# Two modulated layers: retention, selective scan, and two mixture-of-experts feed-forward blocks

A Trainium2 kernel in Tile, and a series of changes to it. Each change is traced through the code, then its result is given.

The kernel keeps all 16 sequences of 256 tokens in the SBUF tiles `X[b]` and runs two layers over them. Layer 0 applies chunked retention in groups of four sequences, then a feed-forward block in which each of eight experts selects 64 tokens of each sequence through `max` and `match_replace`. Layer 1 takes two sequences per step: `front` projects and forms the step sizes, `scan` runs 16 state recurrences on VectorE and sums them into `ya`, and `back` gates, projects and normalises; a top-two expert block follows. TensorE writes PSUM pools whose slots rotate by tag, and ScalarE or VectorE read those slots out. The framework derives the semaphore waits between conflicting accesses, and the slot releases, from the recorded reads and writes.

## The inputs

The reference program's inputs, by name, type and shape:

~~~text
L0_attn_x: float32 [16, 256, 128]
L0_attn_Wq: float32 [128, 128]
L0_attn_Wk: float32 [128, 128]
L0_attn_Wv: float32 [128, 128]
L0_attn_Wo: float32 [128, 128]
L0_attn_gn_weight: float32 [128]
L0_attn_gn_bias: float32 [128]
L0_ffn_gate_w: float32 [128, 8]
L0_ffn_w1: float32 [8, 128, 512]
L0_ffn_w2: float32 [8, 512, 128]
L0_c: float32 [16, 128]
L0_wmod: float32 [128, 768]
L1_attn_W_in: float32 [552, 128]
L1_attn_W_dt: float32 [256, 8]
L1_attn_b_dt: float32 [256]
L1_attn_A_log: float32 [256, 16]
L1_attn_D: float32 [256]
L1_attn_conv_w: float32 [256, 1, 4]
L1_attn_conv_b: float32 [256]
L1_attn_W_out: float32 [128, 256]
L1_attn_ln_g: float32 [128]
L1_attn_ln_b: float32 [128]
L1_ffn_rms_weight: float32 [128]
L1_ffn_gate_w: float32 [8, 128]
L1_ffn_w1: float32 [8, 448, 128]
L1_ffn_w2: float32 [8, 128, 448]
L1_ffn_w3: float32 [8, 448, 128]
L1_c: float32 [16, 128]
L1_wmod: float32 [128, 768]
~~~

## The kernel

This version passes the check below.

~~~python
import math
from contextlib import ExitStack
import numpy as np
import concourse.bass as bass
import concourse.tile as tile
from concourse import mybir
from concourse._compat import with_exitstack
F32 = mybir.dt.float32
AF = mybir.ActivationFunctionType
ALU = mybir.AluOpType
AX = mybir.AxisListType
PSUM = bass.MemoryType.PSUM
P = 128
B, L, D = 16, 256, 128
NCH = L // P
H0, DH = 8, 16
E, CAP, HF = 8, 64, 512
DI, DS, DR, DC = 256, 16, 8, 4
FI, FC, NFC = 448, 112, 4
NB = B // 2
T = 2 * L
PK0 = dict(wq=(0, 128), wk=(128, 256), wv=(256, 384), wo=(384, 512), gn=(512, 514), gate=(514, 522), c=(522, 554))
PK1 = dict(xs=(0, 256), z=(256, 512), bc=(512, 640), dt=(640, 648), wo=(648, 904), bdt=(904, 906),
           alog=(906, 938), dd=(938, 940), cw=(940, 948), cb=(948, 950), rms=(950, 951), gate=(951, 959))
C0 = dict(dec=(0, 1024), kdec=(1024, 1152), qdec=(1152, 1280), bd=(1280, 1408), gmean=(1408, 1536),
          iota=(1536, 1600), even=(1600, 1601), odd=(1601, 1602))
C1 = dict(ident=(0, 128), rmean=(128, 256), sel8=(256, 1280))
def _constants():
    p = np.arange(P)
    head = p // DH
    lin = np.linspace(math.log(1.0 / 32.0), math.log(1.0 / 512.0), H0)
    gam = (1.0 - np.exp(lin).astype(np.float32)).astype(np.float32).astype(np.float64)
    diff = p[None, :] - p[:, None]
    dec = np.where(diff >= 0, gam[:, None, None] ** np.maximum(diff, 0)[None], 0.0)
    c0 = np.zeros((P, 1602), np.float32)
    c0[:, 0:1024] = dec.transpose(1, 0, 2).reshape(P, 1024)
    c0[:, 1024:1152] = gam[head][None, :] ** (P - 1 - p)[:, None]
    c0[:, 1152:1280] = gam[head][:, None] ** (p + 1)[None, :]
    same = (head[:, None] == head[None, :]).astype(np.float32)
    c0[:, 1280:1408] = same
    c0[:, 1408:1536] = same / DH
    c0[:, 1536:1600] = np.arange(1, CAP + 1)[None, :]
    c0[:, 1600] = head % 2 == 0
    c0[:, 1601] = head % 2 == 1
    c1 = np.zeros((P, 1280), np.float32)
    c1[:, 0:128] = np.eye(P)
    c1[:, 128:256] = 1.0 / D
    for k in range(8):
        c1[p % 32 == k, 256 + k * P : 256 + (k + 1) * P] = 1.0
    sel16 = np.zeros((B, B, P), np.float32)
    sel16[np.arange(B), np.arange(B), :] = 1.0
    return c0, c1, sel16.reshape(B, B * P)
@with_exitstack
def adaln_two_layers(ctx: ExitStack, tc: tile.TileContext, a: dict, out: bass.AP):
    nc = tc.nc
    pp = ctx.enter_context(tc.tile_pool(name="pp", bufs=1))
    sm = ctx.enter_context(tc.tile_pool(name="sm", bufs=3))
    def fixed(pool, shape, name):
        return pool.tile(shape, F32, tag=name, name=name)
    X = [fixed(pp, [P, NCH, D], f"x{b}") for b in range(B)]
    xsrc = a["x"].rearrange("(b c p) d -> b p c d", c=NCH, p=P)
    c1 = fixed(pp, [P, 1280], "c1")
    pk0 = fixed(pp, [P, 554], "pk0")
    for b in range(4):
        nc.sync.dma_start(X[b], xsrc[b])
    nc.scalar.dma_start(pk0, a["pk0"])
    nc.scalar.dma_start(c1, a["c1"])
    ident = c1[:, 0:128]
    rmean = c1[:, 128:256]
    sel8 = c1[:, 256:1280].rearrange("p (k m) -> p k m", k=8)
    eps = fixed(pp, [P, 3], "eps")
    nc.gpsimd.memset(eps[:, 0:1], 1e-5)
    nc.gpsimd.memset(eps[:, 1:2], 1e-6)
    nc.gpsimd.memset(eps[:, 2:3], 1.0)
    eps5, eps6, one1 = eps[:, 0:1], eps[:, 1:2], eps[:, 2:3]
    def w0(k):
        return pk0[:, PK0[k][0] : PK0[k][1]]
    mods = [fixed(pp, [P, 4, B], f"mods{l}") for l in range(2)]
    grow = [fixed(pp, [B, 2, D], f"grow{l}") for l in range(2)]
    with tc.tile_pool(name="su", bufs=1) as su, tc.tile_pool(name="sups", bufs=2, space=PSUM) as sups:
        wmod = [fixed(su, [P, 6 * D], f"wmod{l}") for l in range(2)]
        for l in range(2):
            nc.gpsimd.dma_start(wmod[l], a[f"wmod{l}"])
        sc = fixed(su, [P, 2, B], "sc")
        nc.scalar.activation(sc.rearrange("p l b -> p (l b)"), w0("c"), AF.Silu)
        for l in range(2):
            pm = sups.tile([P, 4, B], F32, tag="pm", name=f"pm{l}")
            for i, j in enumerate((0, 1, 3, 4)):
                nc.tensor.matmul(pm[:, i, :], wmod[l][:, j * D : (j + 1) * D], sc[:, l, :], start=True, stop=True)
            for i in range(4):
                if i % 2 == 0:
                    nc.vector.tensor_copy(mods[l][:, i, :], pm[:, i, :])
                else:
                    nc.vector.tensor_scalar(mods[l][:, i, :], pm[:, i, :], 1.0, None, ALU.add)
            pg = sups.tile([B, 2, D], F32, tag="pg", name=f"pg{l}")
            for i, j in enumerate((2, 5)):
                nc.tensor.matmul(pg[:, i, :], sc[:, l, :], wmod[l][:, j * D : (j + 1) * D], start=True, stop=True)
            g = su.tile([B, 2, D], F32, tag="g", name=f"g{l}")
            sg = su.tile([B, 2, D], F32, tag="sg", name=f"sg{l}")
            ab = su.tile([B, 2, D], F32, tag="ab", name=f"ab{l}")
            nc.vector.tensor_copy(g, pg)
            nc.vector.tensor_scalar(sg, g, 0.0, 2.0, ALU.is_ge, ALU.mult)
            nc.vector.scalar_tensor_tensor(ab, g, -1.0, g, ALU.mult, ALU.max)
            nc.vector.tensor_scalar(ab, ab, 0.25, None, ALU.max)
            nc.vector.scalar_tensor_tensor(grow[l], sg, -1.0, ab, ALU.add, ALU.mult)
    def row_tables(rows, tabs, selp, psp):
        for b in range(B):
            n = rows.shape[1]
            pt = psp.tile([P, 512], F32, tag="w", name=f"pt{b}")
            nc.tensor.matmul(pt[:, :n], selp[:, b * P : (b + 1) * P], rows, start=True, stop=True)
            nc.any.tensor_copy(tabs[b], pt[:, :n])
    def ln_stats(srcs):
        n = len(srcs)
        st = sm.tile([P, n, 6], F32, tag=f"st{n}", name="st")
        mv = sm.tile([P, n, 2], F32, tag=f"mv{n}", name="mv")
        sd = sm.tile([P, n], F32, tag=f"sd{n}", name="sd")
        rs = sm.tile([P, n], F32, tag=f"rs{n}", name="rs")
        for i, s in enumerate(srcs):
            nc.vector.bn_stats(st[:, i, :], s)
        for i in range(n):
            nc.vector.bn_aggr(mv[:, i, :], st[:, i, :])
        nc.scalar.activation(sd, mv[:, :, 1], AF.Sqrt, bias=eps5)
        nc.vector.reciprocal(rs, sd)
        return mv, rs
    def ln_apply(o, s, mv, rs, i):
        nc.vector.tensor_scalar(o, s, mv[:, i, 0:1], rs[:, i : i + 1], ALU.subtract, ALU.mult)
    def modulate(o, s, l, which, b):
        nc.scalar.activation(
            o, s, AF.Identity,
            bias=mods[l][:, 2 * which, b : b + 1], scale=mods[l][:, 2 * which + 1, b : b + 1],
        )
    def both(tab, n=NCH):
        return tab.unsqueeze(1).to_broadcast([P, n, D])
    with tc.tile_pool(name="p0", bufs=1) as p0:
        c0 = fixed(p0, [P, 1602], "c0")
        nc.scalar.dma_start(c0, a["c0"])
        sel16 = fixed(p0, [B, B * P], "sel16")
        nc.scalar.dma_start(sel16, a["sel16"])
        for b in range(4, B):
            nc.sync.dma_start(X[b], xsrc[b])
        fw1 = fixed(p0, [P, E, HF], "fw1")
        fw2 = fixed(p0, [P, E, 4, D], "fw2")
        nc.sync.dma_start(fw1, a["fw1"].rearrange("p (e h) -> p e h", e=E))
        nc.sync.dma_start(fw2, a["fw2"].rearrange("p (e h c) -> p e h c", e=E, h=4))
        def k0(k):
            return c0[:, C0[k][0] : C0[k][1]]
        dec = k0("dec").rearrange("p (j n) -> p j n", j=4)
        even, odd = k0("even"), k0("odd")
        XN = [fixed(p0, [P, NCH, D], f"xn{b}") for b in range(B)]
        tab0 = [fixed(p0, [P, 2 * D], f"tab0_{b}") for b in range(B)]
        wveo = fixed(p0, [P, 2, D], "wveo")
        nc.gpsimd.memset(wveo, 0.0)
        wv4 = w0("wv").rearrange("p (j q e) -> p j q e", q=2, e=DH)
        for par in range(2):
            nc.gpsimd.tensor_copy(
                wveo[:, par, :].rearrange("p (j q e) -> p j q e", q=2, e=DH)[:, :, par, :], wv4[:, :, par, :]
            )
        slot_tok = fixed(p0, [P, NCH, B, E], "slot_tok")
        p_tok = fixed(p0, [P, NCH, B, E], "p_tok")
        with tc.tile_pool(name="at", bufs=2) as at, tc.tile_pool(name="yt", bufs=8) as ytp, tc.tile_pool(
            name="ps_sc", bufs=4, space=PSUM
        ) as ps_sc, tc.tile_pool(name="ps_w", bufs=3, space=PSUM) as ps_w, tc.tile_pool(
            name="ps_g", bufs=1, space=PSUM
        ) as ps_g:
            gs = ps_g.tile([P, NCH, B, E], F32, tag="gs", name="gs")
            row_tables(grow[0].rearrange("b i d -> b (i d)"), tab0, sel16, ps_w)
            def transposed(xn, l, which, b, name):
                pt = ps_w.tile([P, 512], F32, tag="w", name=f"ptr_{name}{b}")
                for ch in range(NCH):
                    nc.tensor.transpose(pt[:, ch * P : (ch + 1) * P], xn[:, ch, :], ident)
                hT = at.tile([P, L], F32, tag="hT", name=f"hT_{name}{b}")
                modulate(hT, pt[:, :L], l, which, b)
                return hT
            yTs, gst = {}, {}
            def attention(g):
                bs = range(4 * g, 4 * g + 4)
                mv, rs = ln_stats([X[b][:, ch, :] for b in bs for ch in range(NCH)])
                gst[g] = sm.tile([P, 4, 2], F32, tag="gst", name=f"gst{g}")
                for i, b in enumerate(bs):
                    xn = at.tile([P, NCH, D], F32, tag="xna", name=f"xna{b}")
                    for ch in range(NCH):
                        ln_apply(xn[:, ch, :], X[b][:, ch, :], mv, rs, NCH * i + ch)
                    hT = transposed(xn, 0, 0, b, "a")
                    pqk = ps_w.tile([P, 2, L], F32, tag="w", name=f"pqk{b}")
                    nc.tensor.matmul(pqk[:, 0, :], w0("wq"), hT, start=True, stop=True)
                    nc.tensor.matmul(pqk[:, 1, :], w0("wk"), hT, start=True, stop=True)
                    q = at.tile([P, L], F32, tag="q", name=f"q{b}")
                    ke = at.tile([P, L], F32, tag="ke", name=f"ke{b}")
                    ko = at.tile([P, L], F32, tag="ko", name=f"ko{b}")
                    nc.scalar.copy(q, pqk[:, 0, :])
                    nc.vector.tensor_scalar(ke, pqk[:, 1, :], even, None, ALU.mult)
                    nc.scalar.activation(ko, pqk[:, 1, :], AF.Copy, scale=odd)
                    qd = at.tile([P, P], F32, tag="qd", name=f"qd{b}")
                    nc.gpsimd.tensor_tensor(qd, q[:, P:L], k0("qdec"), ALU.mult)
                    pv = ps_w.tile([P, NCH, 2 * D], F32, tag="w", name=f"pv{b}")
                    for ch in range(NCH):
                        nc.tensor.matmul(
                            pv[:, ch, :], hT[:, ch * P : (ch + 1) * P], wveo.rearrange("p q d -> p (q d)"),
                            start=True, stop=True,
                        )
                    v = at.tile([P, NCH, 2 * D], F32, tag="v", name=f"v{b}")
                    nc.scalar.copy(v, pv)
                    pk = ps_w.tile([P, 512], F32, tag="w", name=f"pk{b}")
                    nc.tensor.matmul(pk[:, 0:P], hT[:, 0:P], w0("wk"), start=True, stop=True)
                    kd = at.tile([P, D], F32, tag="kd", name=f"kd{b}")
                    nc.vector.tensor_tensor(kd, pk[:, 0:P], k0("kdec"), ALU.mult)
                    pst = ps_w.tile([P, 512], F32, tag="w", name=f"pst{b}")
                    nc.tensor.matmul(pst[:, 0:D], kd, v[:, 0, 0:D], start=True, stop=False)
                    nc.tensor.matmul(pst[:, 0:D], kd, v[:, 0, D : 2 * D], start=False, stop=True)
                    S = at.tile([P, D], F32, tag="S", name=f"S{b}")
                    nc.vector.tensor_tensor(S, pst[:, 0:D], k0("bd"), ALU.mult)
                    pr = []
                    for j in range(4):
                        psj = ps_sc.tile([P, NCH, 2, P], F32, tag="sc", name=f"sc{b}_{j}")
                        r = slice(32 * j, 32 * j + 32)
                        for ch in range(NCH):
                            cs = slice(ch * P, (ch + 1) * P)
                            for par, kk in enumerate((ke, ko)):
                                nc.tensor.matmul(psj[:, ch, par, :], kk[r, cs], q[r, cs], start=True, stop=True)
                        prj = at.tile([P, NCH, 2, P], F32, tag=f"pr{j}", name=f"pr{b}_{j}")
                        nc.vector.tensor_tensor(
                            prj.rearrange("p c q t -> p c (q t)"), psj.rearrange("p c q t -> p c (q t)"),
                            dec[:, j, :].unsqueeze(1).to_broadcast([P, NCH, 2 * P]), ALU.mult,
                        )
                        pr.append(prj)
                    py = ps_w.tile([P, 512], F32, tag="w", name=f"py{b}")
                    for ch in range(NCH):
                        cs = slice(ch * P, (ch + 1) * P)
                        if ch > 0:
                            nc.tensor.matmul(py[:, cs], S, qd, start=True, stop=False, skip_group_check=True)
                        for par in range(2):
                            for j in range(4):
                                r = slice(32 * j, 32 * j + 32)
                                nc.tensor.matmul(
                                    py[r, cs], v[:, ch, par * D + 32 * j : par * D + 32 * j + 32], pr[j][:, ch, par, :],
                                    start=(par == 0 and ch == 0), stop=(par == 1), skip_group_check=True,
                                )
                    yT = ytp.tile([P, L], F32, tag="yT", name=f"yT{b}")
                    nc.scalar.copy(yT, py[:, :L])
                    yTs[b] = yT
                    st = sm.tile([P, 6], F32, tag="yst", name=f"yst{b}")
                    nc.vector.bn_stats(st, yT)
                    nc.vector.bn_aggr(gst[g][:, i, :], st)
            def finish_attention(g):
                bs = range(4 * g, 4 * g + 4)
                mv = gst[g]
                m4 = sm.tile([P, 4], F32, tag="m4", name=f"m4_{g}")
                nc.vector.tensor_copy(m4, mv[:, :, 0])
                pm = ps_w.tile([P, 512], F32, tag="w", name=f"pgm{g}")
                nc.tensor.matmul(pm[:, 0:4], k0("gmean"), m4, start=True, stop=True)
                gm = sm.tile([P, 4], F32, tag="gm", name=f"gm{g}")
                nc.vector.tensor_copy(gm, pm[:, 0:4])
                dm = sm.tile([P, 4], F32, tag="dm", name=f"dm{g}")
                nc.vector.tensor_tensor(dm, m4, gm, ALU.subtract)
                nc.vector.tensor_tensor(dm, dm, dm, ALU.mult)
                nc.vector.tensor_tensor(dm, dm, mv[:, :, 1], ALU.add)
                pv = ps_w.tile([P, 512], F32, tag="w", name=f"pgv{g}")
                nc.tensor.matmul(pv[:, 0:4], k0("gmean"), dm, start=True, stop=True)
                sd = sm.tile([P, 4], F32, tag="gsd", name=f"gsd{g}")
                nc.scalar.activation(sd, pv[:, 0:4], AF.Sqrt, bias=eps5)
                rs = sm.tile([P, 4], F32, tag="grs", name=f"grs{g}")
                nc.vector.reciprocal(rs, sd)
                gw, gb = pk0[:, 512:513], pk0[:, 513:514]
                scl = sm.tile([P, 4], F32, tag="gscl", name=f"gscl{g}")
                nc.vector.tensor_scalar(scl, rs, gw, None, ALU.mult)
                for i, b in enumerate(bs):
                    yn = at.tile([P, L], F32, tag="yn", name=f"yn{b}")
                    nc.vector.tensor_scalar(yn, yTs[b], gm[:, i : i + 1], scl[:, i : i + 1], ALU.subtract, ALU.mult)
                    nc.gpsimd.tensor_scalar(yn, yn, gb, None, ALU.add)
                    po = ps_w.tile([P, NCH, D], F32, tag="w", name=f"po{b}")
                    for ch in range(NCH):
                        nc.tensor.matmul(po[:, ch, :], yn[:, ch * P : (ch + 1) * P], w0("wo"), start=True, stop=True)
                    t = at.tile([P, NCH, D], F32, tag="res", name=f"res{b}")
                    nc.vector.tensor_tensor(t, po, both(tab0[b][:, 0:D]), ALU.mult)
                    nc.gpsimd.tensor_tensor(X[b], X[b], t, ALU.add)
            def gate(g):
                bs = range(4 * g, 4 * g + 4)
                mv, rs = ln_stats([X[b][:, ch, :] for b in bs for ch in range(NCH)])
                for i, b in enumerate(bs):
                    for ch in range(NCH):
                        ln_apply(XN[b][:, ch, :], X[b][:, ch, :], mv, rs, NCH * i + ch)
                    hT = transposed(XN[b], 0, 1, b, "f")
                    for ch in range(NCH):
                        nc.tensor.matmul(
                            gs[:, ch, b, :], hT[:, ch * P : (ch + 1) * P], w0("gate"), start=True, stop=True
                        )
            attention(0)
            for g in range(4):
                if g < 3:
                    attention(g + 1)
                finish_attention(g)
                gate(g)
            g3 = gs.rearrange("p c b e -> p (c b) e")
            p3 = p_tok.rearrange("p c b e -> p (c b) e")
            N = NCH * B
            mx = sm.tile([P, N], F32, tag="gmx", name="gmx")
            nc.vector.tensor_reduce(mx, g3, AX.X, ALU.max)
            nc.vector.tensor_tensor(p3, g3, mx.unsqueeze(2).to_broadcast([P, N, E]), ALU.subtract)
            nc.scalar.activation(p3, p3, AF.Exp)
            nc.vector.tensor_reduce(mx, p3, AX.X, ALU.add)
            nc.vector.reciprocal(mx, mx)
            nc.vector.tensor_tensor(p3, p3, mx.unsqueeze(2).to_broadcast([P, N, E]), ALU.mult)
            pT = ps_w.tile([P, 512], F32, tag="w", name="pT")
            for ch in range(NCH):
                nc.tensor.transpose(pT[:, ch * P : (ch + 1) * P], p_tok[:, ch].rearrange("p b e -> p (b e)"), ident)
            wk = [at.tile([P, L], F32, tag=f"wk{i}", name=f"wk{i}", bufs=1) for i in range(2)]
            nc.vector.tensor_copy(wk[0], pT[:, :L])
            for r in range(CAP // 8):
                m8 = sm.tile([P, 8], F32, tag="m8", name=f"m8_{r}")
                nc.vector.max(m8, wk[r % 2])
                nc.vector.match_replace(wk[(r + 1) % 2], m8, wk[r % 2], -1.0)
            taken = at.tile([P, L], F32, tag="taken", name="taken", bufs=1)
            ones = at.tile([P, L], F32, tag="ones", name="ones", bufs=1)
            slot = at.tile([P, L], F32, tag="slot", name="slot", bufs=1)
            nc.gpsimd.memset(ones, 1.0)
            nc.vector.tensor_scalar(taken, wk[(CAP // 8) % 2], 0.0, None, ALU.is_lt)
            nc.vector.tensor_tensor_scan(slot, ones, taken, 0.0, ALU.mult, ALU.add)
            nc.vector.tensor_tensor(slot, slot, taken, ALU.mult)
            psl = ps_w.tile([P, 512], F32, tag="w", name="psl")
            for ch in range(NCH):
                nc.tensor.transpose(psl[:, ch * P : (ch + 1) * P], slot[:, ch * P : (ch + 1) * P], ident)
            nc.vector.tensor_copy(slot_tok.rearrange("p c b e -> p (c b e)"), psl[:, :L])
        with tc.tile_pool(name="ff", bufs=2) as ff, tc.tile_pool(name="fgt", bufs=6) as fgt, tc.tile_pool(
            name="ps_f", bufs=8, space=PSUM
        ) as ps_f:
            iota = k0("iota").unsqueeze(1).to_broadcast([P, E, CAP])
            def gather(q):
                xin = ff.tile([P, E, 4, CAP], F32, tag="xin", name=f"xin{q}")
                gts = []
                for bi in range(4):
                    b = 4 * q + bi
                    px = ps_f.tile([P, 512], F32, tag="f", name=f"px{b}")
                    gt = fgt.tile([P, 4, NCH, P], F32, tag="gt", name=f"gt{b}")
                    gsel = []
                    for ch in range(NCH):
                        gg = ff.tile([P, E, CAP], F32, tag=f"gg{ch}", name=f"gg{b}_{ch}")
                        nc.vector.tensor_tensor(
                            gg, slot_tok[:, ch, b, :].unsqueeze(2).to_broadcast([P, E, CAP]), iota, ALU.is_equal
                        )
                        gsel.append(gg)
                    for ch in range(NCH):
                        nc.tensor.matmul(
                            px, XN[b][:, ch, :], gsel[ch].rearrange("p e l -> p (e l)"),
                            start=(ch == 0), stop=(ch == NCH - 1),
                        )
                    modulate(xin[:, :, bi, :], px.rearrange("p (e l) -> p e l", e=E), 0, 1, b)
                    for ch in range(NCH):
                        gp = ff.tile([P, E, CAP], F32, tag=f"gp{ch}", name=f"gp{b}_{ch}")
                        nc.gpsimd.tensor_tensor(
                            gp, gsel[ch], p_tok[:, ch, b, :].unsqueeze(2).to_broadcast([P, E, CAP]), ALU.mult
                        )
                        pg = ps_f.tile([P, 4, P], F32, tag="f", name=f"pgt{b}_{ch}")
                        for ep in range(4):
                            nc.tensor.transpose(
                                pg[:, ep, :], gp[:, 2 * ep : 2 * ep + 2, :].rearrange("p e l -> p (e l)"), ident
                            )
                        nc.vector.tensor_copy(gt[:, :, ch, :], pg)
                    gts.append(gt)
                return xin, gts
            def experts(q, xin):
                ysb = ff.tile([P, 4, 4, D], F32, tag="ysb", name=f"ysb{q}", bufs=1)
                for ep in range(4):
                    hs = []
                    for e2 in range(2):
                        e = 2 * ep + e2
                        hg = ff.tile([P, 4, 4 * CAP], F32, tag=f"hg{e2}", name=f"hg{q}_{e}")
                        for hp in range(2):
                            ph = ps_f.tile([P, 2, 4 * CAP], F32, tag="f", name=f"ph{q}_{e}_{hp}")
                            for hh in range(2):
                                hc = 2 * hp + hh
                                nc.tensor.matmul(
                                    ph[:, hh, :], fw1[:, e, hc * P : (hc + 1) * P],
                                    xin[:, e].rearrange("p b l -> p (b l)"), start=True, stop=True,
                                )
                            nc.scalar.activation(hg[:, 2 * hp : 2 * hp + 2, :], ph, AF.Gelu)
                        hs.append(hg)
                    py = ps_f.tile([P, 4, D], F32, tag="f", name=f"pye{q}_{ep}")
                    for bi in range(4):
                        for hc in range(4):
                            for e2 in range(2):
                                nc.tensor.matmul(
                                    py[e2 * CAP : (e2 + 1) * CAP, bi, :], hs[e2][:, hc, bi * CAP : (bi + 1) * CAP],
                                    fw2[:, 2 * ep + e2, hc, :], start=(hc == 0), stop=(hc == 3),
                                )
                    nc.vector.tensor_copy(ysb[:, :, ep, :], py)
                return ysb
            def scatter(q, ysb, gts):
                for bi in range(4):
                    b = 4 * q + bi
                    po = ps_f.tile([P, NCH, D], F32, tag="f", name=f"pos{b}")
                    for ch in range(NCH):
                        for ep in range(4):
                            nc.tensor.matmul(
                                po[:, ch, :], gts[bi][:, ep, ch, :], ysb[:, bi, ep, :], start=(ep == 0), stop=(ep == 3)
                            )
                    t = ff.tile([P, NCH, D], F32, tag="fres", name=f"fres{b}")
                    nc.vector.tensor_tensor(t, po, both(tab0[b][:, D : 2 * D]), ALU.mult)
                    nc.gpsimd.tensor_tensor(X[b], X[b], t, ALU.add)
            got = gather(0)
            for q in range(4):
                xin, gts = got
                ysb = experts(q, xin)
                if q < 3:
                    got = gather(q + 1)
                scatter(q, ysb, gts)
    p1 = ctx.enter_context(tc.tile_pool(name="p1", bufs=1))
    pk1 = fixed(p1, [P, 959], "pk1")
    wdt = fixed(p1, [DR, DI], "wdt")
    nc.sync.dma_start(pk1, a["pk1"])
    nc.sync.dma_start(wdt, a["wdt"])
    lnr = fixed(p1, [B, 2, D], "lnr")
    nc.sync.dma_start(lnr, a["lnr"].rearrange("b (i d) -> b i d", i=2))
    w1 = fixed(p1, [P, E, FI], "w1")
    w3 = fixed(p1, [P, E, FI], "w3")
    w2 = fixed(p1, [FC, E, NFC, D], "w2")
    nc.sync.dma_start(w1, a["w1"].rearrange("p (e i) -> p e i", e=E))
    nc.sync.dma_start(w3, a["w3"].rearrange("p (e i) -> p e i", e=E))
    nc.sync.dma_start(w2, a["w2"].rearrange("p (e i h) -> p e i h", e=E, i=NFC))
    def k1(k):
        return pk1[:, PK1[k][0] : PK1[k][1]]
    def chunk_srcs(k):
        return [X[b][:, ch, :] for b in (2 * k, 2 * k + 1) for ch in range(NCH)]
    def normed(k, which, pool, tpool, psp, tag, hbufs):
        srcs = chunk_srcs(k)
        mv, rs = ln_stats(srcs)
        xn = tpool.tile([P, 4, D], F32, tag="xn", name=f"xn_{which}_{k}")
        pt = psp.tile([P, 512], F32, tag="w", name=f"ptn_{which}_{k}")
        for i, s in enumerate(srcs):
            ln_apply(xn[:, i, :], s, mv, rs, i)
            nc.tensor.transpose(pt[:, i * P : (i + 1) * P], xn[:, i, :], ident)
        hT = pool.tile([P, T], F32, tag=tag, name=f"hT_{which}_{k}", bufs=hbufs)
        for i in range(2):
            modulate(hT[:, i * L : (i + 1) * L], pt[:, i * L : (i + 1) * L], 1, which, 2 * k + i)
        return hT
    with ExitStack() as mctx:
        mt = mctx.enter_context(tc.tile_pool(name="mt", bufs=1))
        ps_bc = mctx.enter_context(tc.tile_pool(name="ps_bc", bufs=4, space=PSUM))
        ps_y = mctx.enter_context(tc.tile_pool(name="ps_y", bufs=1, space=PSUM))
        ps_m = mctx.enter_context(tc.tile_pool(name="ps_m", bufs=2, space=PSUM))
        rows = fixed(mt, [B, 2, D], "rows")
        for i in range(2):
            nc.vector.tensor_tensor(rows[:, i, :], grow[1][:, 0, :], lnr[:, i, :], ALU.mult)
        tab1 = [fixed(mt, [P, 2 * D], f"tab1_{b}") for b in range(B)]
        with tc.tile_pool(name="mse", bufs=1) as mse:
            sel = fixed(mse, [B, B * P], "selm")
            nc.sync.dma_start(sel, a["sel16"])
            row_tables(rows.rearrange("b i d -> b (i d)"), tab1, sel, ps_m)
        ma = mctx.enter_context(tc.tile_pool(name="ma", bufs=2))
        ml = mctx.enter_context(tc.tile_pool(name="ml", bufs=3))
        A = fixed(mt, [P, 2, DS], "A")
        nc.scalar.activation(A.rearrange("p c n -> p (c n)"), k1("alog"), AF.Exp)
        nc.vector.tensor_scalar(A, A, -1.0, None, ALU.mult)
        cw = k1("cw").rearrange("p (c k) -> p c k", c=2)
        def front(k):
            hT = normed(k, 0, ma, ma, ps_m, "hTm", 2)
            def proj(w, c, name):
                pj = ps_m.tile([P, 512], F32, tag="w", name=f"{name}{k}_{c}")
                nc.tensor.matmul(pj, w[:, c * P : (c + 1) * P], hT, start=True, stop=True)
                return pj
            xp = []
            for c in range(2):
                pj = proj(k1("xs"), c, "pxs")
                xpad = ma.tile([P, 2, DC - 1 + L], F32, tag=f"xpad{c}", name=f"xpad{k}_{c}")
                nc.gpsimd.memset(xpad[:, :, 0 : DC - 1], 0.0)
                nc.scalar.copy(xpad[:, :, DC - 1 :], pj.rearrange("p (b t) -> p b t", b=2))
                xp.append(xpad)
            us = []
            for c in range(2):
                acc = ma.tile([P, 2, L], F32, tag="cacc", name=f"cacc{k}_{c}")
                nc.vector.tensor_scalar(
                    acc, xp[c][:, :, DC - 1 :], cw[:, c, DC - 1 : DC], k1("cb")[:, c : c + 1], ALU.mult, ALU.add
                )
                for j in range(DC - 1):
                    nc.vector.scalar_tensor_tensor(
                        acc, xp[c][:, :, j : j + L], cw[:, c, j : j + 1], acc, ALU.mult, ALU.add
                    )
                u = ma.tile([P, T], F32, tag=f"u{c}", name=f"u{k}_{c}")
                nc.scalar.activation(u, acc.rearrange("p b t -> p (b t)"), AF.Silu)
                us.append(u)
            sz = []
            for c in range(2):
                pj = proj(k1("z"), c, "pz")
                z = ma.tile([P, T], F32, tag=f"sz{c}", name=f"sz{k}_{c}")
                nc.scalar.activation(z, pj, AF.Silu)
                sz.append(z)
            pj = proj(k1("bc"), 0, "pbc")
            bc = ma.tile([P, T], F32, tag="bcs", name=f"bcs{k}")
            nc.scalar.copy(bc, pj)
            pd = ps_m.tile([P, 512], F32, tag="w", name=f"pdl{k}")
            nc.tensor.matmul(pd[:DR, :], k1("dt"), hT, start=True, stop=True)
            dl = ma.tile([DR, T], F32, tag="dl", name=f"dl{k}")
            nc.scalar.copy(dl, pd[:DR, :])
            dts, dtus = [], []
            for c in range(2):
                pv = ps_m.tile([P, 512], F32, tag="w", name=f"pdt{k}_{c}")
                nc.tensor.matmul(pv, wdt[:, c * P : (c + 1) * P], dl, start=True, stop=True)
                bias = k1("bdt")[:, c : c + 1]
                y = ma.tile([P, T], F32, tag="spy", name=f"spy{k}_{c}")
                lg = ma.tile([P, T], F32, tag="spl", name=f"spl{k}_{c}")
                d = ma.tile([P, T], F32, tag="spd", name=f"spd{k}_{c}")
                mx = ma.tile([P, T], F32, tag="spm", name=f"spm{k}_{c}")
                dt = ma.tile([P, T], F32, tag=f"dt{c}", name=f"dt{k}_{c}")
                dtu = ma.tile([P, T], F32, tag=f"dtu{c}", name=f"dtu{k}_{c}")
                nc.scalar.activation(y, pv, AF.Abs, bias=bias)
                nc.vector.tensor_scalar(mx, pv, bias, 0.0, ALU.add, ALU.max)
                nc.scalar.activation(y, y, AF.Exp, scale=-1.0)
                nc.scalar.activation(lg, y, AF.Ln, bias=one1)
                nc.vector.tensor_scalar(d, y, 1.0, -1.0, ALU.add, ALU.add)
                nc.gpsimd.tensor_tensor(d, y, d, ALU.subtract)
                nc.gpsimd.tensor_tensor(d, d, lg, ALU.add)
                nc.gpsimd.tensor_tensor(dt, d, mx, ALU.add)
                nc.gpsimd.tensor_tensor(dtu, dt, us[c], ALU.mult)
                dts.append(dt)
                dtus.append(dtu)
            return hT, us, sz, bc, dts, dtus
        def scan(k, bc, dts, dtus):
            ya = [ps_y.tile([P, 512], F32, tag=f"y{c}", name=f"ya{k}_{c}") for c in range(2)]
            for kk in range(8):
                for s in range(2):
                    n = 8 * s + kk
                    wide = []
                    for g in (s, 2 + s):
                        pb = ps_bc.tile([P, 512], F32, tag="bc", name=f"bc{k}_{n}_{g}")
                        r = slice(32 * g, 32 * g + 8)
                        nc.tensor.matmul(pb, sel8[r, kk, :], bc[r, :], start=True, stop=True)
                        wide.append(pb)
                    for c in range(2):
                        dA = ml.tile([P, T], F32, tag="dA", name=f"dA{k}_{n}_{c}")
                        nc.scalar.activation(dA, dts[c], AF.Exp, scale=A[:, c, n : n + 1])
                        dB = ml.tile([P, T], F32, tag="dB", name=f"dB{k}_{n}_{c}")
                        nc.vector.tensor_tensor(dB, dtus[c], wide[0], ALU.mult)
                        h = ml.tile([P, T], F32, tag="h", name=f"h{k}_{n}_{c}")
                        for i in range(2):
                            t = slice(i * L, (i + 1) * L)
                            nc.vector.tensor_tensor_scan(h[:, t], dA[:, t], dB[:, t], 0.0, ALU.mult, ALU.add)
                        hC = ml.tile([P, T], F32, tag="hC", name=f"hC{k}_{n}_{c}")
                        nc.vector.tensor_tensor(hC, h, wide[1], ALU.mult)
                        nc.tensor.matmul(
                            ya[c], ident, hC, start=(kk == 0 and s == 0), stop=(kk == 7 and s == 1)
                        )
            return ya
        def back(k, hT, us, sz, ya):
            yg = []
            for c in range(2):
                y = ma.tile([P, T], F32, tag=f"yg{c}", name=f"yg{k}_{c}")
                nc.vector.scalar_tensor_tensor(y, us[c], k1("dd")[:, c : c + 1], ya[c], ALU.mult, ALU.add)
                nc.gpsimd.tensor_tensor(y, y, sz[c], ALU.mult)
                yg.append(y)
            po = ps_m.tile([P, 4, D], F32, tag="w", name=f"pom{k}")
            wo = k1("wo").rearrange("p (c o) -> p c o", c=2)
            for i in range(4):
                t = slice(i * P, (i + 1) * P)
                nc.tensor.matmul(po[:, i, :], hT[:, t], ident, start=True, stop=False)
                for c in range(2):
                    nc.tensor.matmul(po[:, i, :], yg[c][:, t], wo[:, c, :], start=False, stop=(c == 1))
            o = ma.tile([P, 4, D], F32, tag="om", name=f"om{k}")
            nc.scalar.copy(o, po)
            mv, rs = ln_stats([o[:, i, :] for i in range(4)])
            for i in range(4):
                ln_apply(o[:, i, :], o[:, i, :], mv, rs, i)
            for i in range(2):
                b = 2 * k + i
                ob = o[:, NCH * i : NCH * (i + 1), :]
                nc.gpsimd.tensor_tensor(ob, ob, both(tab1[b][:, 0:D]), ALU.mult)
                nc.gpsimd.tensor_tensor(ob, ob, both(tab1[b][:, D : 2 * D]), ALU.add)
                nc.gpsimd.tensor_tensor(X[b], X[b], ob, ALU.add)
        nxt = front(0)
        for k in range(NB):
            hT, us, sz, bc, dts, dtus = nxt
            ya = scan(k, bc, dts, dtus)
            if k + 1 < NB:
                nxt = front(k + 1)
            back(k, hT, us, sz, ya)
    with tc.tile_pool(name="ft", bufs=1) as ft, tc.tile_pool(name="fa", bufs=2) as fa:
        tab2 = [fixed(ft, [P, D], f"tab2_{b}") for b in range(B)]
        hTs = [None] * NB
        hfs = [None] * NB
        NT = B * NCH
        s16 = fixed(ft, [P, NT, 16], "s16")
        r16 = fixed(ft, [P, NT, 16], "r16")
        cw8 = fixed(ft, [P, NT, E], "cw8")
        with tc.tile_pool(name="ps_p", bufs=3, space=PSUM) as ps_p, tc.tile_pool(
            name="ps_pg", bufs=1, space=PSUM
        ) as ps_pg:
            sel = fixed(ft, [B, B * P], "self")
            nc.sync.dma_start(sel, a["sel16"])
            row_tables(grow[1][:, 1, :], tab2, sel, ps_p)
            gps = ps_pg.tile([P, NT, E], F32, tag="gps", name="gps")
            for k in range(NB):
                hT = normed(k, 1, ft, fa, ps_p, f"hTf{k}", 1)
                sq = fa.tile([P, T], F32, tag="sq", name=f"sq{k}")
                nc.gpsimd.tensor_tensor(sq, hT, hT, ALU.mult)
                pq = ps_p.tile([P, 512], F32, tag="w", name=f"pq{k}")
                nc.tensor.matmul(pq, rmean, sq, start=True, stop=True)
                rr = fa.tile([P, T], F32, tag="rr", name=f"rr{k}")
                nc.scalar.activation(rr, pq, AF.Sqrt, bias=eps6)
                nc.vector.reciprocal(rr, rr)
                hf = ft.tile([P, T], F32, tag=f"hf{k}", name=f"hf{k}")
                nc.vector.scalar_tensor_tensor(hf, hT, k1("rms"), rr, ALU.mult, ALU.mult)
                for i in range(4):
                    nc.tensor.matmul(
                        gps[:, 4 * k + i, :], hf[:, i * P : (i + 1) * P], k1("gate"), start=True, stop=True
                    )
                hTs[k], hfs[k] = hT, hf
            sc8 = s16[:, :, 0:E]
            mx = sm.tile([P, NT], F32, tag="gmx", name="fmx")
            nc.gpsimd.memset(s16, -1.0)
            nc.vector.tensor_reduce(mx, gps, AX.X, ALU.max)
            nc.vector.tensor_tensor(sc8, gps, mx.unsqueeze(2).to_broadcast([P, NT, E]), ALU.subtract)
            nc.scalar.activation(sc8, sc8, AF.Exp)
            nc.vector.tensor_reduce(mx, sc8, AX.X, ALU.add)
            nc.vector.reciprocal(mx, mx)
            nc.vector.tensor_tensor(sc8, sc8, mx.unsqueeze(2).to_broadcast([P, NT, E]), ALU.mult)
            m8 = fixed(ft, [P, NT, 8], "fm8")
            for i in range(NT):
                nc.vector.max(m8[:, i, :], s16[:, i, :])
            ws = sm.tile([P, NT], F32, tag="fws", name="fws")
            nc.vector.tensor_tensor(ws, m8[:, :, 0], m8[:, :, 1], ALU.add)
            nc.vector.reciprocal(ws, ws)
            nc.vector.memset(m8[:, :, 2:8], -1.0)
            for i in range(NT):
                nc.vector.match_replace(r16[:, i, :], m8[:, i, :], s16[:, i, :], -2.0)
            nc.vector.tensor_scalar(cw8, r16[:, :, 0:E], 0.0, None, ALU.is_lt)
            nc.vector.tensor_tensor(cw8, cw8, sc8, ALU.mult)
            nc.vector.tensor_tensor(cw8, cw8, ws.unsqueeze(2).to_broadcast([P, NT, E]), ALU.mult)
        osrc = out.rearrange("(k i p) d -> k p i d", i=4, p=P)
        with tc.tile_pool(name="ps_ag", bufs=5, space=PSUM) as ps_ag, tc.tile_pool(
            name="ps_o", bufs=2, space=PSUM
        ) as ps_o, tc.tile_pool(name="ps_h", bufs=1, space=PSUM) as ps_h:
            for k in range(NB):
                pt = ps_h.tile([P, 4, D], F32, tag="h", name=f"pth{k}")
                for i in range(4):
                    nc.tensor.transpose(pt[:, i, :], hTs[k][:, i * P : (i + 1) * P], ident)
                acc = fa.tile([P, 4, D], F32, tag="acc", name=f"acc{k}")
                nc.scalar.copy(acc, pt)
                for e in range(E):
                    m = fa.tile([FC, NFC, T], F32, tag="m", name=f"m{k}_{e}")
                    for ic in range(NFC):
                        cols = slice(ic * FC, (ic + 1) * FC)
                        pa = ps_ag.tile([FC, T], F32, tag="ag", name=f"pa{k}_{e}_{ic}")
                        pg = ps_ag.tile([FC, T], F32, tag="ag", name=f"pg{k}_{e}_{ic}")
                        nc.tensor.matmul(pa, w1[:, e, cols], hfs[k], start=True, stop=True)
                        nc.tensor.matmul(pg, w3[:, e, cols], hfs[k], start=True, stop=True)
                        sl = fa.tile([FC, T], F32, tag="sl", name=f"sl{k}_{e}_{ic}", bufs=3)
                        nc.scalar.activation(sl, pa, AF.Silu)
                        nc.vector.tensor_tensor(m[:, ic, :], sl, pg, ALU.mult)
                    po = ps_o.tile([P, 4, D], F32, tag="o", name=f"po{k}_{e}")
                    for i in range(4):
                        for ic in range(NFC):
                            nc.tensor.matmul(
                                po[:, i, :], m[:, ic, i * P : (i + 1) * P], w2[:, e, ic, :],
                                start=(ic == 0), stop=(ic == NFC - 1),
                            )
                    for i in range(4):
                        nc.vector.scalar_tensor_tensor(
                            acc[:, i, :], po[:, i, :], cw8[:, 4 * k + i, e : e + 1], acc[:, i, :], ALU.mult, ALU.add
                        )
                for i in range(2):
                    b = 2 * k + i
                    ab = acc[:, NCH * i : NCH * (i + 1), :]
                    nc.gpsimd.tensor_tensor(ab, ab, both(tab2[b]), ALU.mult)
                    nc.gpsimd.tensor_tensor(ab, ab, X[b], ALU.add)
                nc.sync.dma_start(osrc[k], acc)
def _layout(i):
    def f(k):
        return np.asarray(i[k])
    def col(v, c):
        return v.reshape(c, P).T
    win = f("L1_attn_W_in")
    bc = np.zeros((P, P), win.dtype)
    rows = win[2 * DI : 2 * DI + 2 * DS]
    for g in range(4):
        bc[:, 32 * g : 32 * g + 8] = rows[8 * g : 8 * g + 8].T
    pk0 = [
        f("L0_attn_Wq").T, f("L0_attn_Wk").T, f("L0_attn_Wv").T, f("L0_attn_Wo").T,
        f("L0_attn_gn_weight")[:, None], f("L0_attn_gn_bias")[:, None], f("L0_ffn_gate_w"),
        f("L0_c").T, f("L1_c").T,
    ]
    pk1 = [
        win[:DI].T, win[DI : 2 * DI].T, bc, win[2 * DI + 2 * DS :].T,
        f("L1_attn_W_out").T.reshape(2, P, D).transpose(1, 0, 2).reshape(P, 2 * D),
        col(f("L1_attn_b_dt"), 2),
        f("L1_attn_A_log").reshape(2, P, DS).transpose(1, 0, 2).reshape(P, 2 * DS),
        col(f("L1_attn_D"), 2),
        f("L1_attn_conv_w").reshape(2, P, DC).transpose(1, 0, 2).reshape(P, 2 * DC),
        col(f("L1_attn_conv_b"), 2),
        f("L1_ffn_rms_weight")[:, None], f("L1_ffn_gate_w").T,
    ]
    c0, c1, sel16 = _constants()
    lnr = np.concatenate([f("L1_attn_ln_g"), f("L1_attn_ln_b")])
    return {
        "x": f("L0_attn_x").reshape(B * L, D),
        "pk0": np.concatenate(pk0, axis=1),
        "pk1": np.concatenate(pk1, axis=1),
        "c0": c0,
        "c1": c1,
        "sel16": sel16,
        "wmod0": f("L0_wmod"),
        "wmod1": f("L1_wmod"),
        "fw1": f("L0_ffn_w1").transpose(1, 0, 2).reshape(P, E * HF),
        "fw2": f("L0_ffn_w2").reshape(E, 4, P, D).transpose(2, 0, 1, 3).reshape(P, E * 4 * D),
        "wdt": f("L1_attn_W_dt").T,
        "lnr": np.broadcast_to(lnr, (B, 2 * D)),
        "w1": f("L1_ffn_w1").transpose(2, 0, 1).reshape(P, E * FI),
        "w3": f("L1_ffn_w3").transpose(2, 0, 1).reshape(P, E * FI),
        "w2": f("L1_ffn_w2").reshape(E, D, NFC, FC).transpose(3, 0, 2, 1).reshape(FC, E * NFC * D),
    }
def kernel(**inputs):
    import concourse.bacc as bacc
    from concourse.bass_utils import run_bass_kernel_spmd
    nc = bacc.Bacc("TRN2", target_bir_lowering=False, num_devices=1)
    arrays, aps = {}, {}
    for name, v in _layout(inputs).items():
        v = np.ascontiguousarray(v)
        arrays[f"in_{name}"] = v
        aps[name] = nc.dram_tensor(f"in_{name}", v.shape, mybir.dt.from_np(v.dtype), kind="ExternalInput").ap()
    out = nc.dram_tensor("out_0", (B * L, D), F32, kind="ExternalOutput").ap()
    with tile.TileContext(nc) as tc:
        adaln_two_layers(tc, aps, out)
    r = run_bass_kernel_spmd(nc, [arrays], core_ids=[0])
    return r.results[0]["out_0"].reshape(B, L, D)
~~~

## The check

Each version is built for the chip and then run in the instruction-level simulator with its race detector on. The run must end, and the outputs must be finite and agree with the reference within bounds. A version can fail by a data race (a PSUM bank conflict among them), a semaphore race, a deadlock, NaN or inf, wrong values, a read of memory that it has not written, or a refusal by the build. The simulator fills memory that was never written with NaN and refuses most reads of bytes that still belong to an earlier tile. Tile gives a tile its slot at its first write; tiles of one tag take their slots in the order in which the code first writes them, while other ready work may be reordered; a deadlock over slots is found when the kernel is built.

## Change 1, to the kernel above

~~~diff
--- before.py
+++ after.py
@@ -436,7 +436,7 @@
         mt = mctx.enter_context(tc.tile_pool(name="mt", bufs=1))
         ps_bc = mctx.enter_context(tc.tile_pool(name="ps_bc", bufs=4, space=PSUM))
         ps_y = mctx.enter_context(tc.tile_pool(name="ps_y", bufs=1, space=PSUM))
-        ps_m = mctx.enter_context(tc.tile_pool(name="ps_m", bufs=2, space=PSUM))
+        ps_m = mctx.enter_context(tc.tile_pool(name="ps_m", bufs=3, space=PSUM))
         rows = fixed(mt, [B, 2, D], "rows")
         for i in range(2):
             nc.vector.tensor_tensor(rows[:, i, :], grow[1][:, 0, :], lnr[:, i, :], ALU.mult)
~~~

The change raises `bufs` of the PSUM pool `ps_m` from 2 to 3 and leaves `ps_bc` and `ps_y` as they were. Two things are to be checked: whether the slots of `ps_bc`, `ps_y` and `ps_m` together fit in the eight PSUM banks, and whether each `w` tile of `row_tables`, `front` and `back` is still read out before its slot is written again.

Every PSUM tile of this block is 512 float32 per partition, or 2 KiB, which is exactly one bank. `ps_bc` has one tag, `bc`, with four buffers: four banks. `ps_y` has the tags `y0` and `y1` with one buffer each: two banks. `ps_m` has the single tag `w`, used by `row_tables`, `normed`, `proj`, `pd`, `pv` and `po`; with three buffers it takes three banks.

All three pools are entered into `mctx` and stay open until the block ends, so none can lie over another. Their sum is 4 + 2 + 3 = 9 banks, and a partition has 8. `ps_bc` and `ps_y` are opened first and leave two banks, so `ps_m` cannot be placed.

The rotation of `w` is not at fault. Each `w` tile is written by TensorE and read by ScalarE or VectorE, and a slot is released only after every accessor of its tile, so the tile that takes the slot next would wait for those reads. The pool fails earlier, when its banks are assigned.

Verdict: the build refuses it.

Result: the version was refused by the build.

~~~text
ValueError: Not enough space for pool "ps_m" with 6 kb per partition, max_allocated=0 in MemoryType.PSUM. There was 2 banks left
  Pool allocated at kernel.py:439
  line 719, in kernel: adaln_two_layers(tc, aps, out)
~~~

## Change 2, to the kernel above

~~~diff
--- before.py
+++ after.py
@@ -436,7 +436,7 @@
         mt = mctx.enter_context(tc.tile_pool(name="mt", bufs=1))
         ps_bc = mctx.enter_context(tc.tile_pool(name="ps_bc", bufs=4, space=PSUM))
         ps_y = mctx.enter_context(tc.tile_pool(name="ps_y", bufs=1, space=PSUM))
-        ps_m = mctx.enter_context(tc.tile_pool(name="ps_m", bufs=2, space=PSUM))
+        ps_m = mctx.enter_context(tc.tile_pool(name="ps_m", bufs=3, space=PSUM))
         rows = fixed(mt, [B, 2, D], "rows")
         for i in range(2):
             nc.vector.tensor_tensor(rows[:, i, :], grow[1][:, 0, :], lnr[:, i, :], ALU.mult)
@@ -496,9 +496,9 @@
                 nc.tensor.matmul(pv, wdt[:, c * P : (c + 1) * P], dl, start=True, stop=True)
                 bias = k1("bdt")[:, c : c + 1]
                 y = ma.tile([P, T], F32, tag="spy", name=f"spy{k}_{c}")
-                lg = ma.tile([P, T], F32, tag="spl", name=f"spl{k}_{c}")
-                d = ma.tile([P, T], F32, tag="spd", name=f"spd{k}_{c}")
-                mx = ma.tile([P, T], F32, tag="spm", name=f"spm{k}_{c}")
+                lg = ma.tile([P, T], F32, tag="spl", name=f"spl{k}_{c}", bufs=1)
+                d = ma.tile([P, T], F32, tag="spd", name=f"spd{k}_{c}", bufs=1)
+                mx = ma.tile([P, T], F32, tag="spm", name=f"spm{k}_{c}", bufs=1)
                 dt = ma.tile([P, T], F32, tag=f"dt{c}", name=f"dt{k}_{c}")
                 dtu = ma.tile([P, T], F32, tag=f"dtu{c}", name=f"dtu{k}_{c}")
                 nc.scalar.activation(y, pv, AF.Abs, bias=bias)
@@ -514,7 +514,10 @@
                 dtus.append(dtu)
             return hT, us, sz, bc, dts, dtus
         def scan(k, bc, dts, dtus):
-            ya = [ps_y.tile([P, 512], F32, tag=f"y{c}", name=f"ya{k}_{c}") for c in range(2)]
+            ya = [
+                ps_y.tile([P, 512], F32, tag="y", name=f"ya{k}_0"),
+                ma.tile([P, T], F32, tag="ya", name=f"ya{k}_1"),
+            ]
             for kk in range(8):
                 for s in range(2):
                     n = 8 * s + kk
@@ -533,11 +536,16 @@
                         for i in range(2):
                             t = slice(i * L, (i + 1) * L)
                             nc.vector.tensor_tensor_scan(h[:, t], dA[:, t], dB[:, t], 0.0, ALU.mult, ALU.add)
-                        hC = ml.tile([P, T], F32, tag="hC", name=f"hC{k}_{n}_{c}")
+                        first = kk == 0 and s == 0
+                        if c == 1 and first:
+                            nc.vector.tensor_tensor(ya[1], h, wide[1], ALU.mult)
+                            continue
+                        hC = ml.tile([P, T], F32, tag=f"hC{c}", name=f"hC{k}_{n}_{c}", bufs=2)
                         nc.vector.tensor_tensor(hC, h, wide[1], ALU.mult)
-                        nc.tensor.matmul(
-                            ya[c], ident, hC, start=(kk == 0 and s == 0), stop=(kk == 7 and s == 1)
-                        )
+                        if c == 0:
+                            nc.tensor.matmul(ya[0], ident, hC, start=first, stop=(kk == 7 and s == 1))
+                        else:
+                            nc.gpsimd.tensor_tensor(ya[1], ya[1], hC, ALU.add)
             return ya
         def back(k, hT, us, sz, ya):
             yg = []
~~~

The change accumulates `ya[1]` in an SBUF tile through GpSimd additions, gives `ps_m` a third buffer, splits `hC` into two tags and single-buffers `spl`, `spd` and `spm`. Two things are to be checked: whether the resized pools fit in the eight PSUM banks and in SBUF, and whether `ya[1]` is initialised once per `scan`, receives every later `hC` once and is complete before `back` reads it.

`ps_bc` takes four banks, `ps_y` with the one tag `y` takes one, and `ps_m` takes three: eight banks. In `ma`, `spl`, `spd` and `spm` give back 6 KiB and the two slots of `ya` take 4, so it falls from 88.125 to 86.125 KiB. In `ml`, `hC0` and `hC1` with two slots each replace three of `hC`, so it rises from 24 to 26. With `pp`, `sm`, `p1` and `mt` at 95.6875 KiB the sum stays 207.8125, inside the 208 usable.

At `kk` = 0, `s` = 0, `c` = 1 VectorE writes the product into `ya[1]`, and `continue` skips the rest of that last trip of `c`. The other 15 states each fill an `hC` and add it once with `nc.gpsimd.tensor_tensor(ya[1], ya[1], hC, ALU.add)`, all in SBUF: 16 terms.

The framework makes each addition wait for the previous write of `ya[1]` and for its `hC`. `back` reads `ya[c]` after the last addition by the same dependency. `back(k)` precedes `scan(k + 1)` in the code, so the slots of `ya[0]` and `ya[1]` come free. The single slots of `spl`, `spd` and `spm` come free with the GpSimd additions of the same `c`, which need no tile of the next `c`, and each `hC` slot with the one instruction that reads it.

Verdict: it passes the check.

Result: the version passed the check.

## Change 3, on top of change 2

~~~diff
--- before.py
+++ after.py
@@ -514,10 +514,7 @@
                 dtus.append(dtu)
             return hT, us, sz, bc, dts, dtus
         def scan(k, bc, dts, dtus):
-            ya = [
-                ps_y.tile([P, 512], F32, tag="y", name=f"ya{k}_0"),
-                ma.tile([P, T], F32, tag="ya", name=f"ya{k}_1"),
-            ]
+            ya = [ps_y.tile([P, 512], F32, tag=f"y{c}", name=f"ya{k}_{c}") for c in range(2)]
             for kk in range(8):
                 for s in range(2):
                     n = 8 * s + kk
~~~

The change returns both `ya` tiles to the PSUM pool `ps_y` under tags `y0` and `y1`, and keeps the vector write and GpSimd additions that fill `ya[1]`. Two things are to be checked: whether `ps_bc`, `ps_y` with two tags and `ps_m` with three buffers fit in the eight PSUM banks, and whether every engine that reads or writes `ya[1]` has access to its memory.

`ps_bc` takes four banks, `ps_y` takes one for each of `y0` and `y1`, and `ps_m` takes three. That makes nine banks where a partition has eight, which is a fault. Banks are given out only after the instructions have been traced, however, so an instruction that is refused while it is traced is met before it.

`ya[1]` now lies in PSUM. At `kk` = 0, `s` = 0 it is written by `nc.vector.tensor_tensor(ya[1], h, wide[1], ALU.mult)`; VectorE can write float32 to PSUM, and only `wide[1]` among its inputs is there. At `kk` = 0, `s` = 1, which is `n` = 8, the branch for `c` = 1 reaches `nc.gpsimd.tensor_tensor(ya[1], ya[1], hC, ALU.add)`. Its first input and its output are both PSUM.

The Trainium skill, page "PSUM — Partial Sum Buffer", states that GpSimd can neither read nor write PSUM. The first of the 15 additions of `scan(0)` is therefore an instruction the engine cannot carry out, and the build stops at it.

Verdict: the build refuses it.

Result: the version was refused by the build.

~~~text
ValueError: I-3911 (InstTensorTensor): ins[0], tensor 'ya0_1_3865', is in PSUM, which the Pool engine (nc.gpsimd) cannot read or write, and the compiler refuses it. Issue this instruction on nc.vector or nc.scalar, or give it a tensor in SBUF
  line 724, in kernel: adaln_two_layers(tc, aps, out)
  line 575, in adaln_two_layers: ya = scan(k, bc, dts, dtus)
  line 545, in scan: nc.gpsimd.tensor_tensor(ya[1], ya[1], hC, ALU.add)
~~~

## Change 4, on top of change 2

~~~diff
--- before.py
+++ after.py
@@ -496,9 +496,9 @@
                 nc.tensor.matmul(pv, wdt[:, c * P : (c + 1) * P], dl, start=True, stop=True)
                 bias = k1("bdt")[:, c : c + 1]
                 y = ma.tile([P, T], F32, tag="spy", name=f"spy{k}_{c}")
-                lg = ma.tile([P, T], F32, tag="spl", name=f"spl{k}_{c}", bufs=1)
-                d = ma.tile([P, T], F32, tag="spd", name=f"spd{k}_{c}", bufs=1)
-                mx = ma.tile([P, T], F32, tag="spm", name=f"spm{k}_{c}", bufs=1)
+                lg = ma.tile([P, T], F32, tag="spl", name=f"spl{k}_{c}")
+                d = ma.tile([P, T], F32, tag="spd", name=f"spd{k}_{c}")
+                mx = ma.tile([P, T], F32, tag="spm", name=f"spm{k}_{c}")
                 dt = ma.tile([P, T], F32, tag=f"dt{c}", name=f"dt{k}_{c}")
                 dtu = ma.tile([P, T], F32, tag=f"dtu{c}", name=f"dtu{k}_{c}")
                 nc.scalar.activation(y, pv, AF.Abs, bias=bias)
~~~

The change drops `bufs=1` from `spl`, `spd` and `spm` in `front`, so each tag takes the two buffers of pool `ma` again. Two things are to be checked: whether `ma`, which also holds tag `ya`, fits in SBUF together with `ml`, `mt`, `p1`, `pp` and `sm`, and whether each `lg`, `d` and `mx` tile is read for the last time before its slot is written again.

In the version it starts from, `ma` holds eighteen 2 KiB tags with two slots each, `ya` included, then `spl`, `spd` and `spm` with one slot each, and the two `xpad` tags with 8.125 KiB: `ma` is 86.125 KiB. A second slot for each of the three tags adds 3 × 2 KiB, so `ma` becomes 92.125 KiB. `pp` takes 25.72 KiB, `sm` 3.09, `p1` 49.75 and `mt` 17.13, and with `ma` that is 187.81 KiB.

`ml` opens last. It needs three slots each for `dA`, `dB` and `h`, or 18 KiB, and two each for `hC0` and `hC1`, or 8 KiB: 26 KiB. The sum is 213.81 KiB, and about 208 KiB per partition are usable. Some 20 KiB remain for `ml`, so it cannot be placed.

The reads of the three tags are in order. `lg` is last read by `nc.gpsimd.tensor_tensor(d, d, lg, ALU.add)`, and `d` and `mx` by `nc.gpsimd.tensor_tensor(dt, d, mx, ALU.add)`. With two slots, a tag's third tile waits for the release of one of the first two tiles, which follows these reads of that tile.

Verdict: the build refuses it.

Result: the version was refused by the build.

~~~text
ValueError: Not enough space for pool "ml" with 26 kb per partition, max_allocated=0 in MemoryType.SB. There was 20.03125 kb per partition left
  Pool allocated at kernel.py:449
  line 727, in kernel: adaln_two_layers(tc, aps, out)
~~~

## Change 5, to the kernel above

~~~diff
--- before.py
+++ after.py
@@ -496,9 +496,9 @@
                 nc.tensor.matmul(pv, wdt[:, c * P : (c + 1) * P], dl, start=True, stop=True)
                 bias = k1("bdt")[:, c : c + 1]
                 y = ma.tile([P, T], F32, tag="spy", name=f"spy{k}_{c}")
-                lg = ma.tile([P, T], F32, tag="spl", name=f"spl{k}_{c}")
-                d = ma.tile([P, T], F32, tag="spd", name=f"spd{k}_{c}")
-                mx = ma.tile([P, T], F32, tag="spm", name=f"spm{k}_{c}")
+                lg = ma.tile([P, T], F32, tag="spl", name=f"spl{k}_{c}", bufs=1)
+                d = ma.tile([P, T], F32, tag="spd", name=f"spd{k}_{c}", bufs=1)
+                mx = ma.tile([P, T], F32, tag="spm", name=f"spm{k}_{c}", bufs=1)
                 dt = ma.tile([P, T], F32, tag=f"dt{c}", name=f"dt{k}_{c}")
                 dtu = ma.tile([P, T], F32, tag=f"dtu{c}", name=f"dtu{k}_{c}")
                 nc.scalar.activation(y, pv, AF.Abs, bias=bias)
~~~

The change gives the tags `spl`, `spd` and `spm` in `front` one buffer each instead of the two of pool `ma`. Two things are to be checked: whether the last reads of `lg`, `d` and `mx` for one `c` can finish without waiting on the next `c`'s first writes to those tags, and whether those next writes are held until these reads, GpSimd's included, are done.

For one `c`, `lg` is last read by `nc.gpsimd.tensor_tensor(d, d, lg, ALU.add)`, and `d` and `mx` by `nc.gpsimd.tensor_tensor(dt, d, mx, ALU.add)`. These additions need `y`, `lg`, `d` and `mx` of the same `c` and a slot for `dt`. `y` keeps two slots of `spy`. The tag of `dt` has two slots, and the tile two steps back was last read in `scan(k - 2)`, which stands earlier in the code. Nothing in this chain needs a tile of the next `c`, so the reads finish on their own.

The next `c` first writes `mx` and `d` on VectorE and `lg` on ScalarE. Each is the next tile of a tag with one slot, and the slot is released only after every accessor of the old tile, the GpSimd additions included; semaphores carry that to the writers.

The release of `mx` follows the `dt` addition, which follows this `c`'s write of `d`. VectorE's next `mx` is thus placed behind that `d` and cannot block it. `ma` shrinks by 6 KiB, so the layout fits.

Verdict: it passes the check.

Result: the version passed the check.
